# A change to a kernel

A Trainium2 kernel in Tile. Each change is traced through the code before it is run; then its result is given, and at the end why.

## The inputs

The reference program's inputs, by name, type and shape:

~~~text
x: float32 [4, 512, 512]
ctx_1024: float32 [4, 512, 256]
L0_attn_Wqkv_w: float32 [4096, 512]
L0_attn_Wqkv_b: float32 [4096]
L0_attn_lambda_q1: float32 [128]
L0_attn_lambda_k1: float32 [128]
L0_attn_lambda_q2: float32 [128]
L0_attn_lambda_k2: float32 [128]
L0_attn_subln_w: float32 [256]
L0_attn_out_w: float32 [512, 2048]
L0_attn_out_b: float32 [512]
L0_xattn_in_proj_w: float32 [512, 256]
L0_xattn_conv_w: float32 [512, 1, 4]
L0_xattn_conv_b: float32 [512]
L0_xattn_x_proj_w: float32 [48, 512]
L0_xattn_dt_proj_w: float32 [512, 16]
L0_xattn_dt_proj_b: float32 [512]
L0_xattn_A_log: float32 [512, 16]
L0_xattn_D: float32 [512]
L0_ffn_sw1: float32 [256, 512]
L0_ffn_swg: float32 [256, 512]
L0_ffn_sw2: float32 [512, 256]
L0_ffn_rw1: float32 [16, 256, 128]
L0_ffn_rwg: float32 [16, 256, 128]
L0_ffn_rw2: float32 [16, 128, 256]
L0_ffn_Wg: float32 [16, 512]
L0_ffn_Wdown: float32 [128, 512]
L0_ffn_Wup: float32 [512, 128]
L0_ffn_biases: float32 [16]
~~~

## The kernel

This version passes the check below. Lines that stand in the diff are not repeated here, as marked.

~~~python
import math
from contextlib import ExitStack
import concourse.bass as bass
import concourse.tile as tile
from concourse import mybir
from concourse.masks import make_causal_mask, make_identity
from concourse._compat import with_exitstack
F32 = mybir.dt.float32
AF = mybir.ActivationFunctionType
ALU = mybir.AluOpType
AX = mybir.AxisListType
PSUM = bass.MemoryType.PSUM
DRAM = bass.MemoryType.DRAM
P = 128
B, S, HID = 4, 512, 512
NT = S // P
NH, NG, HD = 8, 4, 128
LAMBDA_INIT = 0.8 - 0.6 * math.exp(-0.3 * 1)
EPS = 1e-5
CTX, DI, NST, DTR, KC = 256, 512, 16, 16, 4
# ... lines 21 to 34 stand in the diff
    tc: tile.TileContext,
    x, xT, ctxT,
    wqkvT, bqkv, bv, lam4, subln, owT, ob,
    inT, convw, convb, xpT, dtT, dtb, alog, dskip,
    sw1T, swgT, sw2T, rw1T, rwgT, rw2T, wgT, wdT, wuT, gbias,
    out,
):
    nc = tc.nc
# ... lines 43 to 50 stand in the diff
    make_identity(nc, ident)
    mhalf = const.tile([P, NT], F32, tag="mhalf", name="mhalf")
    nc.gpsimd.memset(mhalf, -0.5)
    one = const.tile([P, 1], F32, tag="one", name="one")
    nc.gpsimd.memset(one, 1.0)
# ... lines 56 to 343 stand in the diff
                nc.tensor.transpose(pt[:, i * P : (i + 1) * P], res[b][:, i, c * P : (c + 1) * P], ident)
            nc.scalar.copy(x2T[:, c, :], pt)
        pl = ps_m.tile([P, S], F32, tag="mm", name="ps_gate")
        for i in range(NT):
            for c in range(4):
                nc.tensor.matmul(
                    pl[:, i * NE : (i + 1) * NE], lhsT=x2T[:, c, i * P : (i + 1) * P], rhs=w_g[:, c, :],
                    start=(c == 0), stop=(c == 3),
                )
        pr = small.tile([P, NT, NE], F32, tag="pr", name="pr")
        nc.scalar.activation(pr.rearrange("p i e -> p (i e)"), pl[:, : NT * NE], AF.Sigmoid)
        sc = small.tile([P, NT, NE], F32, tag="sc", name="sc")
        nc.vector.tensor_tensor(sc, pr, gb.unsqueeze(1).to_broadcast([P, NT, NE]), ALU.add)
        m8 = small.tile([P, NT, 8], F32, tag="m8", name="m8")
        rp = small.tile([P, NT, NE], F32, tag="rp", name="rp")
        for i in range(NT):
            nc.vector.max(out=m8[:, i, :], in_=sc[:, i, :])
            nc.vector.match_replace(
                out=rp[:, i, :], in_to_replace=m8[:, i, :], in_values=sc[:, i, :], imm_value=-3e38
# ... lines 363 to 436 stand in the diff
        a = np.asarray(a).reshape(-1, P, *shape)
        return np.swapaxes(a, 0, 1)
    d = {
        "x": i["x"],
        "xT": np.swapaxes(i["x"], 1, 2),
        "ctxT": np.swapaxes(i["ctx_1024"], 1, 2),
        "wqkvT": i["L0_attn_Wqkv_w"].T,
        "bqkv": cols(i["L0_attn_Wqkv_b"]),
        "bv": i["L0_attn_Wqkv_b"][3072:],
        "lam4": np.concatenate([i[f"L0_attn_lambda_{n}"] for n in ("q1", "k1", "q2", "k2")]),
        "subln": cols(i["L0_attn_subln_w"]),
        "owT": i["L0_attn_out_w"].T,
        "ob": i["L0_attn_out_b"],
        "inT": i["L0_xattn_in_proj_w"].T,
        "convw": cols(i["L0_xattn_conv_w"], KC),
        "convb": cols(i["L0_xattn_conv_b"]),
        "xpT": i["L0_xattn_x_proj_w"].T,
        "dtT": i["L0_xattn_dt_proj_w"].T,
        "dtb": cols(i["L0_xattn_dt_proj_b"]),
        "alog": cols(i["L0_xattn_A_log"], NST),
        "dskip": cols(i["L0_xattn_D"]),
        "sw1T": i["L0_ffn_sw1"].T,
        "swgT": i["L0_ffn_swg"].T,
        "sw2T": i["L0_ffn_sw2"].T,
        "rw1T": i["L0_ffn_rw1"].transpose(2, 0, 1),
        "rwgT": i["L0_ffn_rwg"].transpose(2, 0, 1),
        "rw2T": i["L0_ffn_rw2"].reshape(NE, LAT, 2, P).transpose(3, 0, 2, 1),
        "wgT": i["L0_ffn_Wg"].T,
        "wdT": i["L0_ffn_Wdown"].T,
        "wuT": i["L0_ffn_Wup"].T,
        "gbias": i["L0_ffn_biases"],
    }
    return {k: np.ascontiguousarray(v) for k, v in d.items()}
def kernel(**inputs):
    import numpy as _np
    import concourse.bacc as _bacc
    from concourse.bass_utils import run_bass_kernel_spmd as _run
    nc = _bacc.Bacc("TRN2", target_bir_lowering=False, num_devices=1)
    arrays, args = {}, []
    for name, a in _layout({k: _np.asarray(v) for k, v in inputs.items()}).items():
        arrays[f"in_{name}_dram"] = a
        args.append(
            nc.dram_tensor(f"in_{name}_dram", a.shape, mybir.dt.from_np(a.dtype), kind="ExternalInput").ap()
        )
    args.append(nc.dram_tensor("out_0_dram", (B, S, HID), F32, kind="ExternalOutput").ap())
    with tile.TileContext(nc) as tc:
        decoder_kernel(tc, *args)
    r = _run(nc, [arrays], core_ids=[0])
    return r.results[0]["out_0_dram"]
~~~

## The check

Each version is built for the chip and then run in the instruction-level simulator with its race detector on. The run must end, and the outputs must be finite and agree with the reference within bounds. A version can fail by a data race, a semaphore race, a deadlock, NaN or inf, wrong values, a read of memory that it has not written, or a refusal by the build. The simulator fills memory that was never written with NaN and refuses most reads of bytes that still belong to an earlier tile. Tile gives a tile its slot at its first write; tiles of one tag take their slots in the order in which the code first writes them, while other ready work may be reordered; a deadlock over slots is found when the kernel is built. The race detector takes semaphore waits and drains, with what follows from them, as order. Queue order serves between TensorE's matmuls and transposes, except in the row-tile case below; on another engine it does not order a compute instruction's write after an earlier compute instruction's read, whatever the distance. It also counts as data races, when nothing orders them, two engines on one PSUM bank and 32-partition quadrant, reads included; two matmuls from different row tiles of one tiling mode into one bank and quadrant; and two Pool instructions in which different Q7 cores both read or both write the same 16 partitions, the cores being counted from each operand's start partition. A wait on an engine's compute instruction covers its earlier compute instructions. Most reads of SBUF or PSUM bytes last written under another tensor's name are refused, padding included.

## Change 1, to the kernel above

~~~diff
--- before.py
+++ after.py
@@ -21,14 +21,23 @@
 ND = DI // P
 LAT, FH, NE, SCALE = 128, 256, 16, 2.5
 NEG = -1e30
-def interleave(main, n_main, side, n_side):
-    done = 0
-    for k, _ in enumerate(main):
-        while done < n_side and done * n_main < (k + 1) * n_side:
+AHEAD = 1200
+PER_UNIT, PER_EXPERT = 54 / 160, 18 / 37
+def hurried(tc, steps, ahead):
+    while True:
+        with tc.high_priority(offset=ahead):
+            try:
+                next(steps)
+            except StopIteration:
+                return
+        yield
+def beside(main, side, per_main):
+    owed = 0.0
+    for _ in main:
+        owed += per_main
+        while owed >= 1:
             next(side, None)
-            done += 1
-    for _ in side:
-        pass
+            owed -= 1
 @with_exitstack
 def decoder_kernel(
     ctx: ExitStack,
@@ -43,8 +52,16 @@
     const = ctx.enter_context(tc.tile_pool(name="const", bufs=1))
     small = ctx.enter_context(tc.tile_pool(name="small", bufs=4))
     dram = ctx.enter_context(tc.tile_pool(name="scratch", bufs=1, space=DRAM))
-    def load(pool, shape, src, tag, bufs=None):
-        t = pool.tile(shape, F32, tag=tag, name=tag, bufs=bufs)
+    sp = ctx.enter_context(tc.tile_pool(name="scan", bufs=1))
+    wk_ = ctx.enter_context(tc.tile_pool(name="work", bufs=2))
+    wp = ctx.enter_context(tc.tile_pool(name="weights", bufs=1))
+    ps_s = ctx.enter_context(tc.tile_pool(name="ps_s", bufs=3, space=PSUM))
+    ps_t = ctx.enter_context(tc.tile_pool(name="ps_t", bufs=1, space=PSUM))
+    ps_o = ctx.enter_context(tc.tile_pool(name="ps_o", bufs=1, space=PSUM))
+    ps_m = ctx.enter_context(tc.tile_pool(name="ps_m", bufs=2, space=PSUM))
+    ps_x = ctx.enter_context(tc.tile_pool(name="ps_x", bufs=1, space=PSUM))
+    def load(pool, shape, src, tag, name=None, bufs=None):
+        t = pool.tile(shape, F32, tag=tag, name=name or tag, bufs=bufs)
         nc.sync.dma_start(out=t, in_=src)
         return t
     ident = const.tile([P, P], F32, tag="ident", name="ident")
@@ -56,288 +73,281 @@
     res = [const.tile([P, NT, HID], F32, tag=f"res{b}", name=f"res{b}") for b in range(B)]
     bc_d = [dram.tile([2, NST, S], F32, tag=f"bc{b}", name=f"bc_d{b}") for b in range(B)]
     y_d = [dram.tile([P, ND, S], F32, tag=f"y{b}", name=f"y_d{b}") for b in range(B)]
+    w_dr = [dram.tile([NE, S], F32, tag=f"w{b}", name=f"w_dr{b}") for b in range(B)]
+    das = [const.tile([P, 2, S], F32, tag=f"da{k}", name=f"da{k}") for k in range(3)]
+    for t in das:
+        nc.gpsimd.memset(t[:, 1, 0:1], 0.0)
     def layernorm(src, dst):
         st = small.tile([P, NT, 6], F32, tag="ln_st", name="ln_st")
         mv = small.tile([P, NT, 2], F32, tag="ln_mv", name="ln_mv")
         ve = small.tile([P, NT], F32, tag="ln_ve", name="ln_ve")
         rs = small.tile([P, NT], F32, tag="ln_rs", name="ln_rs")
+        nb = small.tile([P, NT], F32, tag="ln_nb", name="ln_nb")
         for i in range(NT):
             nc.vector.bn_stats(out=st[:, i, :], in_=src[:, i, :])
             nc.vector.bn_aggr(out=mv[:, i, :], in_=st[:, i, :])
         nc.vector.tensor_scalar(ve, mv[:, :, 1], EPS, None, ALU.add)
         nc.gpsimd.tensor_tensor(rs, ve, mhalf, ALU.pow)
-        for i in range(NT):
-            nc.vector.tensor_scalar(
-                dst[:, i, :], src[:, i, :], mv[:, i, 0:1], rs[:, i : i + 1], ALU.subtract, ALU.mult
+        nc.vector.scalar_tensor_tensor(nb, mv[:, :, 0], -1.0, rs, ALU.mult, ALU.mult)
+        for i in range(NT):
+            nc.scalar.activation(
+                dst[:, i, :], src[:, i, :], AF.Identity, bias=nb[:, i : i + 1], scale=rs[:, i : i + 1]
             )
-    with ExitStack() as st_a:
-        cA = st_a.enter_context(tc.tile_pool(name="cA", bufs=1))
-        wp = st_a.enter_context(tc.tile_pool(name="wA", bufs=1))
-        ap2 = st_a.enter_context(tc.tile_pool(name="attn", bufs=2))
-        mp = st_a.enter_context(tc.tile_pool(name="scan", bufs=1))
-        ps_s = st_a.enter_context(tc.tile_pool(name="ps_s", bufs=2, space=PSUM))
-        ps_t = st_a.enter_context(tc.tile_pool(name="ps_t", bufs=1, space=PSUM))
-        ps_o = st_a.enter_context(tc.tile_pool(name="ps_o", bufs=1, space=PSUM))
-        ps_m = st_a.enter_context(tc.tile_pool(name="ps_m", bufs=2, space=PSUM))
-        def load_group(g):
-            q = slice(g * 512, (g + 1) * 512)
-            k = slice(2048 + g * 256, 2048 + (g + 1) * 256)
-            v = slice(3072 + g * 256, 3072 + (g + 1) * 256)
-            wk = load(wp, [P, 4, 256], wqkvT[:, k].rearrange("(c p) n -> p c n", p=P), "wk")
-            wv = load(wp, [P, 4, 256], wqkvT[:, v].rearrange("(c p) n -> p c n", p=P), "wv")
-            wq = load(wp, [P, 4, 512], wqkvT[:, q].rearrange("(c p) n -> p c n", p=P), "wq")
-            ow = load(wp, [P, 4, HID], owT[g * 512 : (g + 1) * 512, :].rearrange("(c p) n -> p c n", p=P), "ow")
-            return wq, wk, wv, ow
-        def load_xT(b):
-            return load(ap2, [P, 4, S], xT[b].rearrange("(c p) t -> p c t", p=P), "xT")
-        bq = load(cA, [P, 32], bqkv, "bq")
-        w0 = load_group(0)
-        xT0 = load_xT(0)
-        w_in = load(cA, [P, 2, DI], inT.rearrange("(c p) n -> p c n", p=P), "w_in")
-        cw = load(cA, [P, ND, KC], convw, "cw")
-        cb = load(cA, [P, ND], convb, "cb")
-        w_xp = load(cA, [P, ND, 48], xpT.rearrange("(c p) n -> p c n", p=P), "w_xp")
-        w_dt = load(cA, [DTR, DI], dtT, "w_dt")
-        db = load(cA, [P, ND], dtb, "db")
-        dsk = load(cA, [P, ND], dskip, "dsk")
-        a_neg = load(cA, [P, ND, NST], alog, "a_neg")
-        nc.scalar.activation(a_neg, a_neg, AF.Exp)
-        nc.vector.tensor_scalar(a_neg, a_neg, -1.0, None, ALU.mult)
-        bvb = load(cA, [P, NG * 256], bv.partition_broadcast(P), "bvb")
-        obb = load(mp, [P, HID], ob.partition_broadcast(P), "row", bufs=4)
-        sub = load(cA, [P, 2], subln, "sub")
-        nc.vector.tensor_scalar(sub, sub, 1.0 - LAMBDA_INIT, None, ALU.mult)
-        lt = load(mp, [P, 4 * HD], lam4.partition_broadcast(P), "row", bufs=4)
-        lt = lt.rearrange("p (a c d) -> p a c d", a=2, c=2)
-        lp = mp.tile([P, 2, HD], F32, tag="row", name="lp", bufs=4)
-        ls = cA.tile([P, 2], F32, tag="ls", name="ls")
-        nlam = cA.tile([P, 1], F32, tag="nlam", name="nlam")
-        nc.vector.tensor_tensor(lp, lt[:, :, 0, :], lt[:, :, 1, :], ALU.mult)
-        nc.vector.tensor_reduce(ls, lp, AX.X, ALU.add)
-        nc.scalar.activation(ls, ls, AF.Exp)
-        nc.vector.tensor_tensor(nlam, ls[:, 1:2], ls[:, 0:1], ALU.subtract)
-        nc.vector.tensor_scalar(nlam, nlam, -LAMBDA_INIT, None, ALU.add)
-        mask = cA.tile([P, P], F32, tag="mask", name="mask")
-        make_causal_mask(nc, mask, NEG)
+    def load_qkv(g):
+        q = slice(g * 512, (g + 1) * 512)
+        k = slice(2048 + g * 256, 2048 + (g + 1) * 256)
+        v = slice(3072 + g * 256, 3072 + (g + 1) * 256)
+        wk = load(wp, [P, 4, 256], wqkvT[:, k].rearrange("(c p) n -> p c n", p=P), "wk")
+        wv = load(wp, [P, 4, 256], wqkvT[:, v].rearrange("(c p) n -> p c n", p=P), "wv")
+        wq = load(wp, [P, 4, 512], wqkvT[:, q].rearrange("(c p) n -> p c n", p=P), "wq")
+        return wq, wk, wv
+    def load_ow(g):
+        return load(wp, [P, 4, HID], owT[g * 512 : (g + 1) * 512, :].rearrange("(c p) n -> p c n", p=P), "ow")
+    def load_xT(b):
+        return load(wk_, [P, 4, S], xT[b].rearrange("(c p) t -> p c t", p=P), "t8", "xT", bufs=1)
+    xT0 = load_xT(0)
+    w0 = load_qkv(0)
+    bq = load(const, [P, 32], bqkv, "bq")
+    w_in = load(const, [P, 2, DI], inT.rearrange("(c p) n -> p c n", p=P), "w_in")
+    cw = load(const, [P, ND, KC], convw, "cw")
+    cb = load(const, [P, ND], convb, "cb")
+    cT0 = load(sp, [P, 2, S], ctxT[0].rearrange("(c p) t -> p c t", p=P), "pair", "cT", bufs=2)
+    bvb = load(const, [P, NG * 256], bv.partition_broadcast(P), "bvb")
+    w_xp = load(const, [P, ND, 48], xpT.rearrange("(c p) n -> p c n", p=P), "w_xp")
+    w_dt = load(const, [DTR, DI], dtT, "w_dt")
+    db = load(const, [P, ND], dtb, "db")
+    dsk = load(const, [P, ND], dskip, "dsk")
+    a_neg = load(const, [P, ND, NST], alog, "a_neg")
+    nc.scalar.activation(a_neg, a_neg, AF.Exp)
+    nc.vector.tensor_scalar(a_neg, a_neg, -1.0, None, ALU.mult)
+    sub = load(const, [P, 2], subln, "sub")
+    nc.vector.tensor_scalar(sub, sub, 1.0 - LAMBDA_INIT, None, ALU.mult)
+    lt = load(sp, [P, 4 * HD], lam4.partition_broadcast(P), "xm", "lt", bufs=2)
+    lt = lt.rearrange("p (a c d) -> p a c d", a=2, c=2)
+    lp = sp.tile([P, 2, HD], F32, tag="xm", name="lp", bufs=2)
+    ls = const.tile([P, 2], F32, tag="ls", name="ls")
+    nlam = const.tile([P, 1], F32, tag="nlam", name="nlam")
+    nc.vector.tensor_tensor(lp, lt[:, :, 0, :], lt[:, :, 1, :], ALU.mult)
+    nc.vector.tensor_reduce(ls, lp, AX.X, ALU.add)
+    nc.scalar.activation(ls, ls, AF.Exp)
+    nc.vector.tensor_tensor(nlam, ls[:, 1:2], ls[:, 0:1], ALU.subtract)
+    nc.vector.tensor_scalar(nlam, nlam, -LAMBDA_INIT, None, ALU.add)
+    mask = const.tile([P, S], F32, tag="mask", name="mask")
+    nc.gpsimd.memset(mask[:, : S - P], 0.0)
+    make_causal_mask(nc, mask[:, S - P :], NEG)
+    obb = load(wk_, [P, HID], ob.partition_broadcast(P), "pT", "obb")
+    for b in range(B):
+        nc.sync.dma_start(out=res[b], in_=x[b].rearrange("(i p) d -> p i d", p=P))
+        nc.gpsimd.tensor_tensor(res[b], res[b], obb.unsqueeze(1).to_broadcast([P, NT, HID]), ALU.add)
+    qk_scale = HD ** -0.5
+    def project_T(dst, w, n, xTb, col):
+        ps = ps_m.tile([P, S], F32, tag="mm", name="ps_qk")
+        for c in range(4):
+            nc.tensor.matmul(
+                ps, lhsT=w[:, c, n * P : (n + 1) * P], rhs=xTb[:, c, :], start=(c == 0), stop=(c == 3)
+            )
+        nc.scalar.activation(dst, ps, AF.Identity, bias=bq[:, col : col + 1])
+    def attention():
+        for g in range(NG):
+            wq, wk, wv = w0 if g == 0 else load_qkv(g)
+            ow = load_ow(g)
+            for b in range(B):
+                xTb = xT0 if g == 0 and b == 0 else load_xT(b)
+                kT = wk_.tile([P, 2, S], F32, tag="kT", name="kT")
+                for c in range(2):
+                    project_T(kT[:, c, :], wk, c, xTb, 16 + g * 2 + c)
+                v = wk_.tile([P, NT, 256], F32, tag="v", name="v")
+                for i in range(NT):
+                    ps = ps_m.tile([P, S], F32, tag="mm", name="ps_v")
+                    for c in range(4):
+                        nc.tensor.matmul(
+                            ps[:, :256], lhsT=xTb[:, c, i * P : (i + 1) * P], rhs=wv[:, c, :],
+                            start=(c == 0), stop=(c == 3),
+                        )
+                    nc.vector.tensor_tensor(
+                        v[:, i, :], ps[:, :256], bvb[:, g * 256 : (g + 1) * 256], ALU.add
+                    )
+                yield
+                qTs = []
+                for hh in range(2):
+                    qT = wk_.tile([P, 2, S], F32, tag="qT", name="qT")
+                    for c in range(2):
+                        project_T(qT[:, c, :], wq, hh * 2 + c, xTb, (g * 2 + hh) * 2 + c)
+                    qTs.append(qT)
+                oTs = []
+                for hh in range(2):
+                    qT = qTs[hh]
+                    o = wk_.tile([P, NT, 256], F32, tag="o", name="o")
+                    ms = small.tile([P, NT], F32, tag="ms", name="ms")
+                    for i in range(NT):
+                        w = (i + 1) * P
+                        nm = small.tile([P, 2], F32, tag="nm", name="nm")
+                        sm = small.tile([P, 2], F32, tag="sm", name="sm")
+                        e = wk_.tile([P, 2, S], F32, tag="e", name="e")
+                        for c in range(2):
+                            s = ps_s.tile([P, S], F32, tag="s", name="s")
+                            nc.tensor.matmul(
+                                s[:, :w], lhsT=qT[:, c, i * P : w], rhs=kT[:, c, :w], start=True, stop=True
+                            )
+                            nc.vector.tensor_tensor_reduce(
+                                out=e[:, c, :w], in0=s[:, :w], in1=mask[:, S - w :], scale=-qk_scale, scalar=3e38,
+                                op0=ALU.add, op1=ALU.min, accum_out=nm[:, c : c + 1],
+                            )
+                            nc.scalar.activation(
+                                e[:, c, :w], e[:, c, :w], AF.Exp, bias=nm[:, c : c + 1], scale=-1.0,
+                                accum_out=sm[:, c : c + 1],
+                            )
+                        rl = small.tile([P, 2], F32, tag="rl", name="rl")
+                        cf = small.tile([P, 1], F32, tag="cf", name="cf")
+                        nc.vector.reciprocal(rl, sm)
+                        nc.vector.scalar_tensor_tensor(
+                            cf, sm[:, 0:1], nlam, rl[:, 1:2], ALU.mult, ALU.mult
+                        )
+                        nc.vector.scalar_tensor_tensor(
+                            e[:, 0, :w], e[:, 1, :w], cf, e[:, 0, :w], ALU.mult, ALU.add
+                        )
+                        pt = ps_t.tile([P, S], F32, tag="tr", name="pt")
+                        for j in range(i + 1):
+                            nc.tensor.transpose(
+                                pt[:, j * P : (j + 1) * P], e[:, 0, j * P : (j + 1) * P], ident
+                            )
+                        pT = wk_.tile([P, S], F32, tag="pT", name="pT")
+                        nc.scalar.copy(pT[:, :w], pt[:, :w])
+                        po = ps_o.tile([P, 256], F32, tag="po", name="po")
+                        for j in range(i + 1):
+                            nc.tensor.matmul(
+                                po, lhsT=pT[:, j * P : (j + 1) * P], rhs=v[:, j, :],
+                                start=(j == 0), stop=(j == i),
+                            )
+                        nc.scalar.activation(o[:, i, :], po, AF.Copy, scale=rl[:, 0:1])
+                        sq = wk_.tile([P, 256], F32, tag="sq", name="sq", bufs=1)
+                        nc.scalar.activation(sq, o[:, i, :], AF.Square, accum_out=ms[:, i : i + 1])
+                        yield
+                    rs = small.tile([P, NT], F32, tag="rs", name="rs")
+                    nc.vector.tensor_scalar(ms, ms, 1.0 / 256, EPS, ALU.mult, ALU.add)
+                    nc.gpsimd.tensor_tensor(rs, ms, mhalf, ALU.pow)
+                    for i in range(NT):
+                        nc.scalar.activation(o[:, i, :], o[:, i, :], AF.Copy, scale=rs[:, i : i + 1])
+                    oT = wk_.tile([P, 2, S], F32, tag="oT", name="oT")
+                    for c in range(2):
+                        pt = ps_t.tile([P, S], F32, tag="tr", name="pt_o")
+                        for i in range(NT):
+                            nc.tensor.transpose(
+                                pt[:, i * P : (i + 1) * P], o[:, i, c * P : (c + 1) * P], ident
+                            )
+                        nc.scalar.activation(oT[:, c, :], pt, AF.Copy, scale=sub[:, c : c + 1])
+                    oTs.append(oT)
+                for i in range(NT):
+                    ps = ps_m.tile([P, HID], F32, tag="mm", name="ps_out")
+                    for c in range(4):
+                        nc.tensor.matmul(
+                            ps, lhsT=oTs[c // 2][:, c % 2, i * P : (i + 1) * P], rhs=ow[:, c, :],
+                            start=(c == 0), stop=(c == 3),
+                        )
+                    nc.vector.tensor_tensor(res[b][:, i, :], res[b][:, i, :], ps, ALU.add)
+                if g == NG - 1:
+                    layernorm(res[b], res[b])
+                yield
+    def scan():
+        turn = 0
         for b in range(B):
-            nc.sync.dma_start(out=res[b], in_=x[b].rearrange("(i p) d -> p i d", p=P))
-            nc.gpsimd.tensor_tensor(
-                res[b], res[b], obb.unsqueeze(1).to_broadcast([P, NT, HID]), ALU.add
+            cT = cT0 if b == 0 else load(
+                sp, [P, 2, S], ctxT[b].rearrange("(c p) t -> p c t", p=P), "pair", "cT", bufs=2
             )
-        qk_scale = HD ** -0.5
-        def project_T(dst, w, n, xTb, col):
-            ps = ps_m.tile([P, S], F32, tag="mm", name="ps_qk")
-            for c in range(4):
+            y = sp.tile([P, ND, S], F32, tag="y", name="y")
+            dt = sp.tile([P, ND, S], F32, tag="dt", name="dt")
+            du = sp.tile([P, ND, S], F32, tag="du", name="du")
+            for d in range(ND):
+                ps = ps_x.tile([P, S], F32, tag="x", name="ps_in")
+                for c in range(2):
+                    nc.tensor.matmul(
+                        ps, lhsT=w_in[:, c, d * P : (d + 1) * P], rhs=cT[:, c, :], start=(c == 0), stop=(c == 1)
+                    )
+                xm = sp.tile([P, S + KC - 1], F32, tag="xm", name="xm", bufs=2)
+                nc.gpsimd.memset(xm[:, : KC - 1], 0.0)
+                nc.scalar.copy(xm[:, KC - 1 :], ps)
+                cv = dt[:, d, :]
+                nc.vector.tensor_scalar(
+                    cv, xm[:, :S], cw[:, d, 0:1], cb[:, d : d + 1], ALU.mult, ALU.add
+                )
+                for k in range(1, KC):
+                    nc.vector.scalar_tensor_tensor(
+                        cv, xm[:, k : k + S], cw[:, d, k : k + 1], cv, ALU.mult, ALU.add
+                    )
+            yield
+            nc.scalar.activation(du, dt, AF.Sigmoid)
+            nc.gpsimd.tensor_tensor(y, dt, du, ALU.mult)
+            ps = ps_x.tile([P, S], F32, tag="x", name="ps_x")
+            for d in range(ND):
                 nc.tensor.matmul(
-                    ps, lhsT=w[:, c, n * P : (n + 1) * P], rhs=xTb[:, c, :], start=(c == 0), stop=(c == 3)
+                    ps[:48, :], lhsT=w_xp[:, d, :], rhs=y[:, d, :], start=(d == 0), stop=(d == ND - 1)
                 )
-            nc.scalar.activation(dst, ps, AF.Identity, bias=bq[:, col : col + 1])
-        def attention():
-            for g in range(NG):
-                wq, wk, wv, ow = w0 if g == 0 else load_group(g)
-                for b in range(B):
-                    xTb = xT0 if g == 0 and b == 0 else load_xT(b)
-                    kT = ap2.tile([P, 2, S], F32, tag="kT", name="kT")
-                    for c in range(2):
-                        project_T(kT[:, c, :], wk, c, xTb, 16 + g * 2 + c)
-                    v = ap2.tile([P, NT, 256], F32, tag="v", name="v")
-                    for i in range(NT):
-                        ps = ps_m.tile([P, S], F32, tag="mm", name="ps_v")
-                        for c in range(4):
-                            nc.tensor.matmul(
-                                ps[:, :256], lhsT=xTb[:, c, i * P : (i + 1) * P], rhs=wv[:, c, :],
-                                start=(c == 0), stop=(c == 3),
-                            )
-                        nc.vector.tensor_tensor(
-                            v[:, i, :], ps[:, :256], bvb[:, g * 256 : (g + 1) * 256], ALU.add
-                        )
-                    yield
-                    oTs = []
-                    for hh in range(2):
-                        qT = ap2.tile([P, 2, S], F32, tag="qT", name="qT")
-                        for c in range(2):
-                            project_T(qT[:, c, :], wq, hh * 2 + c, xTb, (g * 2 + hh) * 2 + c)
-                        o = ap2.tile([P, NT, 256], F32, tag="o", name="o")
-                        ms = small.tile([P, NT], F32, tag="ms", name="ms")
-                        for i in range(NT):
-                            w = (i + 1) * P
-                            s = ps_s.tile([P, 2, S], F32, tag="s", name="s")
-                            for c in range(2):
-                                nc.tensor.matmul(
-                                    s[:, c, :w], lhsT=qT[:, c, i * P : w], rhs=kT[:, c, :w], start=True, stop=True
-                                )
-                            nc.vector.tensor_tensor(
-                                s[:, :, i * P : w], s[:, :, i * P : w],
-                                mask.unsqueeze(1).to_broadcast([P, 2, P]), ALU.add,
-                            )
-                            nm = small.tile([P, 2], F32, tag="nm", name="nm")
-                            nc.vector.tensor_reduce(nm, s[:, :, :w], AX.X, ALU.max)
-                            nc.vector.tensor_scalar(nm, nm, -qk_scale, None, ALU.mult)
-                            e = ap2.tile([P, 2, S], F32, tag="e", name="e")
-                            sm = small.tile([P, 2], F32, tag="sm", name="sm")
-                            for c in range(2):
-                                nc.scalar.activation(
-                                    e[:, c, :w], s[:, c, :w], AF.Exp, bias=nm[:, c : c + 1], scale=qk_scale,
-                                    accum_out=sm[:, c : c + 1],
-                                )
-                            nc.vector.reciprocal(sm, sm)
-                            nc.vector.tensor_tensor(sm[:, 1:2], sm[:, 1:2], nlam, ALU.mult)
-                            nc.vector.tensor_scalar(e[:, 0, :w], e[:, 0, :w], sm[:, 0:1], None, ALU.mult)
-                            nc.vector.scalar_tensor_tensor(
-                                e[:, 0, :w], e[:, 1, :w], sm[:, 1:2], e[:, 0, :w], ALU.mult, ALU.add
-                            )
-                            pt = ps_t.tile([P, S], F32, tag="tr", name="pt")
-                            for j in range(i + 1):
-                                nc.tensor.transpose(
-                                    pt[:, j * P : (j + 1) * P], e[:, 0, j * P : (j + 1) * P], ident
-                                )
-                            pT = ap2.tile([P, S], F32, tag="pT", name="pT")
-                            nc.scalar.copy(pT[:, :w], pt[:, :w])
-                            po = ps_o.tile([P, 256], F32, tag="po", name="po")
-                            for j in range(i + 1):
-                                nc.tensor.matmul(
-                                    po, lhsT=pT[:, j * P : (j + 1) * P], rhs=v[:, j, :],
-                                    start=(j == 0), stop=(j == i),
-                                )
-                            nc.scalar.copy(o[:, i, :], po)
-                            sq = ap2.tile([P, 256], F32, tag="sq", name="sq")
-                            nc.scalar.activation(sq, o[:, i, :], AF.Square, accum_out=ms[:, i : i + 1])
-                            yield
-                        rs = small.tile([P, NT], F32, tag="rs", name="rs")
-                        nc.vector.tensor_scalar(ms, ms, 1.0 / 256, EPS, ALU.mult, ALU.add)
-                        nc.gpsimd.tensor_tensor(rs, ms, mhalf, ALU.pow)
-                        for i in range(NT):
-                            nc.vector.tensor_scalar(o[:, i, :], o[:, i, :], rs[:, i : i + 1], None, ALU.mult)
-                        oT = ap2.tile([P, 2, S], F32, tag="oT", name="oT", bufs=3)
-                        for c in range(2):
-                            pt = ps_t.tile([P, S], F32, tag="tr", name="pt_o")
-                            for i in range(NT):
-                                nc.tensor.transpose(
-                                    pt[:, i * P : (i + 1) * P], o[:, i, c * P : (c + 1) * P], ident
-                                )
-                            nc.scalar.activation(oT[:, c, :], pt, AF.Copy, scale=sub[:, c : c + 1])
-                        oTs.append(oT)
-                    for i in range(NT):
-                        ps = ps_m.tile([P, HID], F32, tag="mm", name="ps_out")
-                        for c in range(4):
-                            nc.tensor.matmul(
-                                ps, lhsT=oTs[c // 2][:, c % 2, i * P : (i + 1) * P], rhs=ow[:, c, :],
-                                start=(c == 0), stop=(c == 3),
-                            )
-                        nc.vector.tensor_tensor(res[b][:, i, :], res[b][:, i, :], ps, ALU.add)
-                    if g == NG - 1:
-                        layernorm(res[b], res[b])
-                    yield
-        def scan():
-            for b in range(B):
-                cT = load(mp, [P, 2, S], ctxT[b].rearrange("(c p) t -> p c t", p=P), "pair", bufs=2)
-                y = mp.tile([P, ND, S], F32, tag="y", name="y")
-                dt = mp.tile([P, ND, S], F32, tag="dt", name="dt")
-                du = mp.tile([P, ND, S], F32, tag="du", name="du")
-                for d in range(ND):
-                    ps = ps_m.tile([P, S], F32, tag="mm", name="ps_in")
-                    for c in range(2):
-                        nc.tensor.matmul(
-                            ps, lhsT=w_in[:, c, d * P : (d + 1) * P], rhs=cT[:, c, :], start=(c == 0), stop=(c == 1)
-                        )
-                    xm = mp.tile([P, S + KC - 1], F32, tag="xm", name="xm", bufs=2)
-                    nc.gpsimd.memset(xm[:, : KC - 1], 0.0)
-                    nc.scalar.copy(xm[:, KC - 1 :], ps)
-                    cv = dt[:, d, :]
-                    nc.vector.tensor_scalar(
-                        cv, xm[:, :S], cw[:, d, 0:1], cb[:, d : d + 1], ALU.mult, ALU.add
-                    )
-                    for k in range(1, KC):
-                        nc.vector.scalar_tensor_tensor(
-                            cv, xm[:, k : k + S], cw[:, d, k : k + 1], cv, ALU.mult, ALU.add
-                        )
+            xd = sp.tile([48, S], F32, tag="xd", name="xd")
+            nc.scalar.copy(xd, ps[:48, :])
+            nc.sync.dma_start(out=bc_d[b].rearrange("t n l -> (t n) l"), in_=xd[DTR:48, :])
+            yield
+            low = []
+            for d in range(ND):
+                ps = ps_x.tile([P, S], F32, tag="x", name="ps_dt")
+                nc.tensor.matmul(
+                    ps, lhsT=w_dt[:, d * P : (d + 1) * P], rhs=xd[:DTR, :], start=True, stop=True
+                )
+                t = du[:, d, :]
+                nc.scalar.activation(t, ps, AF.Abs, bias=db[:, d : d + 1])
+                nc.vector.tensor_scalar(dt[:, d, :], ps, db[:, d : d + 1], 0.0, ALU.add, ALU.max)
+                nc.scalar.activation(t, t, AF.Exp, scale=-1.0)
+                if d % 2 == 0:
+                    low.append(sp.tile([P, 2, S], F32, tag="h", name="lo", bufs=3))
+                lo = low[-1][:, d % 2, :]
+                nc.vector.tensor_scalar(lo, t, 1.0, -1.0, ALU.add, ALU.add)
+                nc.vector.tensor_tensor(lo, t, lo, ALU.subtract)
+            nc.scalar.activation(du, du, AF.Ln, bias=one)
+            for d in range(ND):
+                nc.gpsimd.tensor_tensor(du[:, d, :], du[:, d, :], low[d // 2][:, d % 2, :], ALU.add)
+                nc.gpsimd.tensor_tensor(dt[:, d, :], dt[:, d, :], du[:, d, :], ALU.add)
+                nc.gpsimd.tensor_tensor(du[:, d, :], dt[:, d, :], y[:, d, :], ALU.mult)
+                nc.vector.tensor_scalar(y[:, d, :], y[:, d, :], dsk[:, d : d + 1], None, ALU.mult)
+            for n in range(NST):
+                bc = sp.tile([P, 2, S], F32, tag="pair", name="bc", bufs=2)
+                nc.sync.dma_start(out=bc, in_=bc_d[b][:, n, :].partition_broadcast(P))
+                for d in range(0, ND, 2):
+                    h = sp.tile([P, 2, S], F32, tag="h", name="h", bufs=3)
+                    nc.vector.tensor_tensor(
+                        h, du[:, d : d + 2, :], bc[:, 0:1, :].to_broadcast([P, 2, S]), ALU.mult
+                    )
+                    da = das[turn % 3]
+                    turn += 1
+                    nc.scalar.activation(da[:, 0, :], dt[:, d, :], AF.Exp, scale=a_neg[:, d, n : n + 1])
+                    nc.scalar.activation(
+                        da[:, 1, 1:], dt[:, d + 1, 1:], AF.Exp, scale=a_neg[:, d + 1, n : n + 1]
+                    )
+                    hf = h.rearrange("p a t -> p (a t)")
+                    nc.vector.tensor_tensor_scan(
+                        hf, da.rearrange("p a t -> p (a t)"), hf, 0.0, ALU.mult, ALU.add
+                    )
+                    nc.vector.tensor_tensor(h, h, bc[:, 1:2, :].to_broadcast([P, 2, S]), ALU.mult)
+                    nc.vector.tensor_tensor(y[:, d : d + 2, :], y[:, d : d + 2, :], h, ALU.add)
                 yield
-                nc.scalar.activation(du, dt, AF.Sigmoid)
-                nc.gpsimd.tensor_tensor(y, dt, du, ALU.mult)
-                ps = ps_m.tile([P, S], F32, tag="mm", name="ps_x")
-                for d in range(ND):
-                    nc.tensor.matmul(
-                        ps[:48, :], lhsT=w_xp[:, d, :], rhs=y[:, d, :], start=(d == 0), stop=(d == ND - 1)
-                    )
-                xd = mp.tile([48, S], F32, tag="xd", name="xd")
-                nc.scalar.copy(xd, ps[:48, :])
-                nc.sync.dma_start(out=bc_d[b].rearrange("t n l -> (t n) l"), in_=xd[DTR:48, :])
-                yield
-                low = []
-                for d in range(ND):
-                    ps = ps_m.tile([P, S], F32, tag="mm", name="ps_dt")
-                    nc.tensor.matmul(
-                        ps, lhsT=w_dt[:, d * P : (d + 1) * P], rhs=xd[:DTR, :], start=True, stop=True
-                    )
-                    t = du[:, d, :]
-                    nc.scalar.activation(t, ps, AF.Abs, bias=db[:, d : d + 1])
-                    nc.vector.tensor_scalar(dt[:, d, :], ps, db[:, d : d + 1], 0.0, ALU.add, ALU.max)
-                    nc.scalar.activation(t, t, AF.Exp, scale=-1.0)
-                    lo = mp.tile([P, S], F32, tag="row", name="lo", bufs=4)
-                    nc.vector.tensor_scalar(lo, t, 1.0, -1.0, ALU.add, ALU.add)
-                    nc.vector.tensor_tensor(lo, t, lo, ALU.subtract)
-                    low.append(lo)
-                nc.scalar.activation(du, du, AF.Ln, bias=one)
-                for d in range(ND):
-                    nc.gpsimd.tensor_tensor(du[:, d, :], du[:, d, :], low[d], ALU.add)
-                    nc.gpsimd.tensor_tensor(dt[:, d, :], dt[:, d, :], du[:, d, :], ALU.add)
-                    nc.gpsimd.tensor_tensor(du[:, d, :], dt[:, d, :], y[:, d, :], ALU.mult)
-                    nc.vector.tensor_scalar(y[:, d, :], y[:, d, :], dsk[:, d : d + 1], None, ALU.mult)
-                for n in range(NST):
-                    bc = mp.tile([P, 2, S], F32, tag="pair", name="bc", bufs=2)
-                    nc.sync.dma_start(
-                        out=bc,
-                        in_=bc_d[b][:, n, :].partition_broadcast(P),
-                    )
-                    for d in range(0, ND, 2):
-                        h = mp.tile([P, 2, S], F32, tag="h", name="h", bufs=3)
-                        nc.vector.tensor_tensor(
-                            h, du[:, d : d + 2, :], bc[:, 0:1, :].to_broadcast([P, 2, S]), ALU.mult
-                        )
-                        for k in range(2):
-                            da = mp.tile([P, S], F32, tag="row", name="da", bufs=4)
-                            nc.scalar.activation(
-                                da, dt[:, d + k, :], AF.Exp, scale=a_neg[:, d + k, n : n + 1]
-                            )
-                            nc.vector.tensor_tensor_scan(h[:, k, :], da, h[:, k, :], 0.0, ALU.mult, ALU.add)
-                        nc.vector.tensor_tensor(h, h, bc[:, 1:2, :].to_broadcast([P, 2, S]), ALU.mult)
-                        nc.vector.tensor_tensor(y[:, d : d + 2, :], y[:, d : d + 2, :], h, ALU.add)
-                    yield
-                nc.sync.dma_start(out=y_d[b], in_=y)
-        interleave(attention(), NG * B * 10, scan(), B * (2 + NST))
-    fw = ctx.enter_context(tc.tile_pool(name="fw", bufs=1))
-    fp = ctx.enter_context(tc.tile_pool(name="ffn", bufs=2))
-    ps_t = ctx.enter_context(tc.tile_pool(name="ps_ft", bufs=2, space=PSUM))
-    ps_m = ctx.enter_context(tc.tile_pool(name="ps_fm", bufs=2, space=PSUM))
-    ps_g = ctx.enter_context(tc.tile_pool(name="ps_fg", bufs=3, space=PSUM))
-    ps_a = ctx.enter_context(tc.tile_pool(name="ps_fa", bufs=1, space=PSUM))
-    w_g = load(fw, [P, 4, NE], wgT.rearrange("(c p) n -> p c n", p=P), "w_g")
-    gb = load(fw, [P, NE], gbias.partition_broadcast(P), "gb")
-    w_d = load(fw, [P, 4, LAT], wdT.rearrange("(c p) n -> p c n", p=P), "w_d")
-    w_sg = load(fw, [P, 4, FH], swgT.rearrange("(c p) n -> p c n", p=P), "w_sg")
-    w_s1 = load(fw, [P, 4, FH], sw1T.rearrange("(c p) n -> p c n", p=P), "w_s1")
-    w_s2 = load(fw, [P, 2, HID], sw2T.rearrange("(c p) n -> p c n", p=P), "w_s2")
-    sel = fw.tile([NE, NE, P], F32, tag="sel", name="sel")
-    nc.vector.tensor_copy(sel, ident[:NE, :NE].unsqueeze(2).to_broadcast([NE, NE, P]))
+            nc.sync.dma_start(out=y_d[b], in_=y)
     def glu(pg, ph, dst):
-        r = fp.tile([P, S], F32, tag="relu", name="relu", bufs=3)
+        r = wk_.tile([P, S], F32, tag="e", name="relu")
         nc.scalar.activation(r, pg, AF.Relu)
-        nc.vector.scalar_tensor_tensor(r, pg, 0.0, r, ALU.max, ALU.mult)
+        nc.scalar.activation(r, r, AF.Square)
         nc.vector.tensor_tensor(dst, r, ph, ALU.mult)
     def prologue(b):
-        yb = fp.tile([P, ND, S], F32, tag="yb", name="yb")
-        nc.sync.dma_start(out=yb, in_=y_d[b])
-        sg = fp.tile([P, NT, HID], F32, tag="sg", name="sgx")
-        nc.scalar.activation(sg, res[b], AF.Sigmoid)
-        nc.gpsimd.tensor_tensor(sg, sg, res[b], ALU.mult)
-        nc.vector.tensor_tensor(yb, yb, sg, ALU.mult)
+        yb = load(wk_, [P, ND, S], y_d[b], "t8", "yb", bufs=1)
+        for i in range(NT):
+            sg = wk_.tile([P, HID], F32, tag="pT", name="sg")
+            nc.scalar.activation(sg, res[b][:, i, :], AF.Sigmoid)
+            nc.gpsimd.tensor_tensor(sg, sg, res[b][:, i, :], ALU.mult)
+            nc.vector.tensor_tensor(yb[:, i, :], yb[:, i, :], sg, ALU.mult)
         for i in range(NT):
             pt = ps_t.tile([P, HID], F32, tag="tr", name="pt_y")
             for d in range(ND):
                 nc.tensor.transpose(pt[:, d * P : (d + 1) * P], yb[:, d, i * P : (i + 1) * P], ident)
             nc.vector.tensor_tensor(res[b][:, i, :], res[b][:, i, :], pt, ALU.add)
         layernorm(res[b], res[b])
-        x2T = fp.tile([P, 4, S], F32, tag="x2T", name="x2T")
+        x2T = wk_.tile([P, 4, S], F32, tag="t8", name="x2T", bufs=1)
         for c in range(4):
             pt = ps_t.tile([P, S], F32, tag="tr", name="pt_x")
             for i in range(NT):
@@ -363,74 +373,89 @@
             )
         nc.vector.tensor_tensor(rp, rp, sc, ALU.not_equal)
         nc.vector.tensor_tensor(pr, pr, rp, ALU.mult)
-        sp = small.tile([P, NT], F32, tag="sp", name="sp")
-        nc.vector.tensor_reduce(sp, pr, AX.X, ALU.add)
-        nc.vector.reciprocal(sp, sp)
+        sp_ = small.tile([P, NT], F32, tag="sp", name="sp")
+        nc.vector.tensor_reduce(sp_, pr, AX.X, ALU.add)
+        nc.vector.reciprocal(sp_, sp_)
         nc.vector.scalar_tensor_tensor(
-            pr, pr, SCALE, sp.unsqueeze(2).to_broadcast([P, NT, NE]), ALU.mult, ALU.mult
+            pr, pr, SCALE, sp_.unsqueeze(2).to_broadcast([P, NT, NE]), ALU.mult, ALU.mult
         )
         pt = ps_t.tile([P, S], F32, tag="tr", name="pt_w")
         for i in range(NT):
             nc.tensor.transpose(pt[:NE, i * P : (i + 1) * P], pr[:, i, :], ident)
-        wT = fp.tile([NE, S], F32, tag="wT", name="wT")
-        nc.vector.tensor_copy(wT, pt[:NE, :])
+        wT = wk_.tile([NE, S], F32, tag="sq", name="wT", bufs=1)
+        nc.scalar.copy(wT, pt[:NE, :])
+        nc.sync.dma_start(out=w_dr[b], in_=wT)
         ps = ps_m.tile([P, S], F32, tag="mm", name="ps_lat")
         for c in range(4):
             nc.tensor.matmul(ps, lhsT=w_d[:, c, :], rhs=x2T[:, c, :], start=(c == 0), stop=(c == 3))
-        xl = fp.tile([P, S], F32, tag="xl", name="xl")
+        xl = wk_.tile([P, S], F32, tag="kT", name="xl")
         nc.scalar.copy(xl, ps)
-        sh = fp.tile([P, 2, S], F32, tag="sh", name="sh")
+        sh = wk_.tile([P, 2, S], F32, tag="v", name="sh")
         for k in range(2):
-            pg = ps_g.tile([P, S], F32, tag="gh", name="pg_s")
+            pg = ps_s.tile([P, S], F32, tag="s", name="pg_s")
             for c in range(4):
                 nc.tensor.matmul(
                     pg, lhsT=w_sg[:, c, k * P : (k + 1) * P], rhs=x2T[:, c, :], start=(c == 0), stop=(c == 3)
                 )
-            ph = ps_g.tile([P, S], F32, tag="gh", name="ph_s")
+            ph = ps_s.tile([P, S], F32, tag="s", name="ph_s")
             for c in range(4):
                 nc.tensor.matmul(
                     ph, lhsT=w_s1[:, c, k * P : (k + 1) * P], rhs=x2T[:, c, :], start=(c == 0), stop=(c == 3)
                 )
             glu(pg, ph, sh[:, k, :])
-        return wT, xl, sh
-    ahead = prologue(0)
-    w_u = load(fw, [P, HID], wuT, "w_u")
-    w_rg = load(fw, [P, NE, FH], rwgT, "w_rg")
-    w_r1 = load(fw, [P, NE, FH], rw1T, "w_r1")
-    w_r2 = load(fw, [P, NE, 2, LAT], rw2T, "w_r2")
-    for b in range(B):
-        wT, xl, sh = ahead
-        pa = ps_a.tile([P, S], F32, tag="pa", name="pa")
-        for e in range(NE):
-            if e == NE // 4 and b + 1 < B:
-                ahead = prologue(b + 1)
-            pw = ps_m.tile([P, S], F32, tag="mm", name="ps_w")
-            nc.tensor.matmul(pw, lhsT=sel[:, e, :], rhs=wT, start=True, stop=True)
-            xw = fp.tile([P, S], F32, tag="xw", name="xw", bufs=3)
-            nc.vector.tensor_tensor(xw, xl, pw, ALU.mult)
-            for k in range(2):
-                pg = ps_g.tile([P, S], F32, tag="gh", name="pg")
-                nc.tensor.matmul(pg, lhsT=w_rg[:, e, k * P : (k + 1) * P], rhs=xl, start=True, stop=True)
-                ph = ps_g.tile([P, S], F32, tag="gh", name="ph")
-                nc.tensor.matmul(ph, lhsT=w_r1[:, e, k * P : (k + 1) * P], rhs=xw, start=True, stop=True)
-                ht = fp.tile([P, S], F32, tag="ht", name="ht", bufs=3)
-                glu(pg, ph, ht)
-                nc.tensor.matmul(
-                    pa, lhsT=w_r2[:, e, k, :], rhs=ht,
-                    start=(e == 0 and k == 0), stop=(e == NE - 1 and k == 1),
-                )
-        aT = fp.tile([P, S], F32, tag="aT", name="aT")
-        nc.scalar.copy(aT, pa)
-        for i in range(NT):
-            po = ps_m.tile([P, HID], F32, tag="mm", name="ps_y")
-            for k in range(2):
-                nc.tensor.matmul(
-                    po, lhsT=sh[:, k, i * P : (i + 1) * P], rhs=w_s2[:, k, :], start=(k == 0), stop=False
-                )
-            nc.tensor.matmul(po, lhsT=aT[:, i * P : (i + 1) * P], rhs=w_u, start=False, stop=True)
-            nc.vector.tensor_tensor(res[b][:, i, :], res[b][:, i, :], po, ALU.add)
-        layernorm(res[b], res[b])
-        nc.sync.dma_start(out=out[b].rearrange("(i p) d -> p i d", p=P), in_=res[b])
+        return xl, sh
+    sc_steps = scan()
+    beside(hurried(tc, attention(), AHEAD), sc_steps, PER_UNIT)
+    w_g = load(wp, [P, 4, NE], wgT.rearrange("(c p) n -> p c n", p=P), "w_g")
+    gb = load(wp, [P, NE], gbias.partition_broadcast(P), "gb")
+    w_d = load(wp, [P, 4, LAT], wdT.rearrange("(c p) n -> p c n", p=P), "w_d")
+    w_sg = load(wp, [P, 4, FH], swgT.rearrange("(c p) n -> p c n", p=P), "wk", "w_sg")
+    w_s1 = load(wp, [P, 4, FH], sw1T.rearrange("(c p) n -> p c n", p=P), "wv", "w_s1")
+    w_s2 = load(wp, [P, 2, HID], sw2T.rearrange("(c p) n -> p c n", p=P), "wq", "w_s2")
+    w_u = load(wp, [P, HID], wuT, "ow", "w_u")
+    def feed():
+        ahead = prologue(0)
+        yield
+        for b in range(B):
+            xl, sh = ahead
+            pa = ps_o.tile([P, S], F32, tag="po", name="pa")
+            for e in range(NE):
+                if e == NE // 4 and b + 1 < B:
+                    ahead = prologue(b + 1)
+                w_e = wp.tile([P, 3, FH], F32, tag="w_e", name="w_e", bufs=2)
+                nc.sync.dma_start(out=w_e[:, 0, :], in_=rwgT[:, e, :])
+                nc.sync.dma_start(out=w_e[:, 1, :], in_=rw1T[:, e, :])
+                nc.sync.dma_start(out=w_e[:, 2, :].rearrange("p (k n) -> p k n", k=2), in_=rw2T[:, e, :, :])
+                wb = wk_.tile([P, S], F32, tag="qT", name="wb")
+                nc.sync.dma_start(out=wb, in_=w_dr[b][e, :].partition_broadcast(P))
+                xw = wk_.tile([P, S], F32, tag="oT", name="xw")
+                nc.gpsimd.tensor_tensor(xw, xl, wb, ALU.mult)
+                for k in range(2):
+                    pg = ps_s.tile([P, S], F32, tag="s", name="pg")
+                    nc.tensor.matmul(pg, lhsT=w_e[:, 0, k * P : (k + 1) * P], rhs=xl, start=True, stop=True)
+                    ph = ps_s.tile([P, S], F32, tag="s", name="ph")
+                    nc.tensor.matmul(ph, lhsT=w_e[:, 1, k * P : (k + 1) * P], rhs=xw, start=True, stop=True)
+                    ht = wk_.tile([P, S], F32, tag="o", name="ht")
+                    glu(pg, ph, ht)
+                    nc.tensor.matmul(
+                        pa, lhsT=w_e[:, 2, k * LAT : (k + 1) * LAT], rhs=ht,
+                        start=(e == 0 and k == 0), stop=(e == NE - 1 and k == 1),
+                    )
+                yield
+            aT = wk_.tile([P, S], F32, tag="pT", name="aT")
+            nc.scalar.copy(aT, pa)
+            for i in range(NT):
+                po = ps_m.tile([P, HID], F32, tag="mm", name="ps_y")
+                for k in range(2):
+                    nc.tensor.matmul(
+                        po, lhsT=sh[:, k, i * P : (i + 1) * P], rhs=w_s2[:, k, :], start=(k == 0), stop=False
+                    )
+                nc.tensor.matmul(po, lhsT=aT[:, i * P : (i + 1) * P], rhs=w_u, start=False, stop=True)
+                nc.vector.tensor_tensor(res[b][:, i, :], res[b][:, i, :], po, ALU.add)
+            layernorm(res[b], res[b])
+            nc.sync.dma_start(out=out[b].rearrange("(i p) d -> p i d", p=P), in_=res[b])
+            yield
+    beside(hurried(tc, feed(), AHEAD), sc_steps, PER_EXPERT)
 def _layout(i):
     import numpy as np
     def cols(a, *shape):
~~~

### Trace

1. Hunks in order.
 - `interleave` goes; `hurried` and `beside` arrive, with `AHEAD`, `PER_UNIT = 54/160` and `PER_EXPERT = 18/37`.
 - Pools become global: SBUF `scan`, `work`, `weights`; PSUM `ps_s` 3, `ps_t` 1, `ps_o` 1, `ps_m` 2, `ps_x` 1.
 - New DRAM tiles `w_dr` and three constant tiles `das`.
 - `layernorm` normalises on ScalarE with a new `nb`.
 - Attention: `mask` becomes [P, 512], a fused reduce is used, and softmax normalisation is deferred.
 - Scan: its own PSUM tag, `lo` in tag `h`, one scan over two channels.
 - FFN: tags of `work` and `weights` are reused, expert weights are streamed, `wb` is read from `w_dr`, and all of it becomes the generator `feed()`. The tail of `scan()` runs beside `feed()`.

2. PSUM: 3+1+1+2+1 = 8 banks, each tile at most 512 fp32. That is exactly the eight banks of the Trainium skill's PSUM page. It fits.

3. SBUF bytes per partition, with tiles rounded to 32.
 - const: ident 512, mhalf and one 64, res 32768, das 12288, bq 128, w_in 4096, cw and cb 96, bvb 4096, w_xp 768, w_dt 2048, db and dsk 64, a_neg 256, sub, ls and nlam 96, mask 2048. Total 59328.
 - scan: y, dt, du 24576, xm 4160, xd 2048, h 12288, pair 8192. Total 51264.
 - work: seven tags of 8192 (t8, kT, v, qT, o, e, oT) plus pT 4096 and sq 2048. Total 63488.
 - weights: 4096+4096+8192+8192+256+64+2048+6144 = 33088.
 - small: 1344 × 4 = 5376 for the printed tags.
 Sum 212544 against about 212,800. It fits by less than 300 bytes; a tag in an omitted line could alter this.

4. Fused score reduce. `scale=-qk_scale`, `op0=ALU.add`, `op1=ALU.min`: e is -qk(s+mask), and nm is its minimum, that is minus the scaled maximum. `AF.Exp, bias=nm, scale=-1.0` then gives exp(qk·s − max). For i=0, w=128 and `mask[:, 384:]` is the causal block; for i=3, w=512 gives zeros and then the block. Only one input is in PSUM. Correct.

5. Normalisation. cf = sm0·nlam/sm1, e0 + cf·e1, and later `scale=rl[:, 0:1]` gives e0/sm0 + nlam·e1/sm1. This equals the old result.

6. Does the joined scan leak channel d into d+1? `da[:, 1, 0:1]` is 0.0 from the memset, and the activation writes only `da[:, 1, 1:]`, so the state is multiplied by zero at column 512. All 1024 columns are written before the read. No leak.

7. Slots. Two `qT` live with bufs 2; two `oT` likewise. In the FFN `xl` (kT) and `sh` (v) hold batch b and b+1, two slots, and b+2 is written after b's tail. In t8, `yb` is last read before `x2T` is first written. `lo` takes two of the three h slots and is last read before the n loop needs all three. `pa` has ps_o to itself in the FFN. No cycle is seen.

8. `w_dr[b]` is written in `prologue(b)` by `nc.sync.dma_start(out=w_dr[b], in_=wT)` and read by experts of b, traced later. The writer comes first, and Tile supplies the wait.

9. `y_d[b]`: who writes it before `yb = load(wk_, [P, ND, S], y_d[b], ...)`? The old code drained the scan by `for _ in side: pass` before any FFN. Now the order hangs on counts.
 Scan yields per b: one after the convolution loop, one after `bc_d`, sixteen in the n loop, so 18. `nc.sync.dma_start(out=y_d[b], in_=y)` comes after the eighteenth yield, with no yield of its own. So call 18 stops short of the write: y_d[0] is written in call 19, y_d[1] in 37, y_d[2] in 55, y_d[3] in 73.

10. Calls during attention. Each (g, b) yields 1 + 8 + 1 = 10, so 160 units. 160 × 54/160 = 54 calls at most; rounding in `owed` could only make it 53. y_d[0] and y_d[1] are out; y_d[2] is not.

11. Calls during `feed()`. Unit 1 is prologue(0), and each b gives 16 expert units and a tail, 17. `beside` runs the main unit first and the side calls after it.
 - prologue(1) is in unit 1+5 = 6: y_d[1] is already written.
 - prologue(2) is in unit 1+17+5 = 23. After 22 units, 22·18/37 = 10.7, ten calls, up to call 64. Call 55 is included.
 - prologue(3) is in unit 1+34+5 = 40. After 39 units, 39·18/37 = 18.97, eighteen calls, up to call 72.
 Call 72 stops at the yield of n=15 for b=3. Call 73, which holds the write of y_d[3], comes only after unit 40 (40·18/37 = 19.46).

12. Could anything else close this? `next(side, None)` does not run on to the end, and `hurried` passes units one for one. The only writer of `y_d[3]` is that DMA. The read is therefore traced one call before its write, so no read-after-write dependency exists; the later write would instead be ordered after the read. The Trainium skill's DMA page leaves ordering of a dependent DMA to a semaphore wait, and none is generated here toward this read.

13. The remaining change: `glu` by Relu then Square is relu², same as before. GpSimd operands (`xl`, `wb`, `xw`, `sg`) are all SBUF. These hold.

14. Weighing. Step 11's fault does not depend on the schedule: `prologue(3)` loads 8 KiB per partition from a DRAM tile that no traced instruction has written. The forecast is a refused read of unwritten memory (G). If it were let through, NaN would follow in `res[3]`; a refusal by the builder for a tile read before its first write is the other possibility.

Verdict before the run: it reads memory that it has not written, or goes out of bounds (chance of passing: 4 in 100).

### Result

The version produced NaN or inf.

~~~text
NonfiniteError: y_d3_107 has 262144 nan elements, 100%
~~~

## Trying a fix

Steps 9 to 12 found this fault: the message's `y_d3_107` is the DRAM tile `y_d[3]`, and its 262144 elements, 100%, are the whole 128 × 4 × 512 tile. `PER_EXPERT = 18 / 37` sets the shortfall; a faster rate keeps the overlap.

~~~diff
--- before.py
+++ after.py
@@ -23,5 +23,5 @@
 NEG = -1e30
 AHEAD = 1200
-PER_UNIT, PER_EXPERT = 54 / 160, 18 / 37
+PER_UNIT, PER_EXPERT = 54 / 160, 20 / 37
 def hurried(tc, steps, ahead):
     while True:
~~~

Before unit 40, 39 units now give 39 · 20/37 = 21.08, so 21 side calls. With 54 calls from attention, or 53 if `owed` rounds down, the total is 75 or 74, past the needed 73. Tile then sees the write of `y_d[3]` first and orders the read. No tile is added, and the scan has its own tags and PSUM bank. The risk left is a race or wrong value that the NaN stop hid. Chance of passing: 84 in 100.

The patched version passed the check.

The run confirms that the calls suffice and that no NaN, race or wrong value lay behind the fault; the patched version was not run on a chip. The patch cures the fault, giving up about four `feed()` units of overlap. Moving the `y_d[b]` write before the last `yield` of the batch would put the write of `y_d[3]` in call 72. At the old rate that suffices only if attention gives all 54 calls, since 54 + 18 = 72; with 53 it would still come too late. "The scan has its own tags" is too broad: `lt` and `lp` also use tag `xm`, at setup.

## Why change 1 failed

Two facts decide the case: `next(side, None)` advances the scan by one step only, and Tile orders a read after a write only when the write is traced first. The NaN fill is the simulator's.

A chip would be harmed too (not run): the load reads whatever the DRAM scratch holds, and nothing waits for the right data. The earlier kernel was protected by `for _ in side: pass`, which drained the scan before any FFN code.

The trace in hindsight. The cause was right; the form of the failure was not the first named. Steps 9 to 11 decided it, and their counts hold. The space sum of 212544 bytes also recounts.

Step 14 expected "a refused read of unwritten memory", but the run was reported as NaN. The same step kept NaN as a fallback but put it "in `res[3]`", while the message names the DRAM tile. The build had already settled the doubt in step 3, and the patched version's pass bears out steps 4 to 8. Step 3's caution about "an omitted line" was needless: every line left out of the listing stands in the diff, so its total is complete. No second fault showed.

To carry over. Where a paced generator replaces one that is drained, count the `next` calls made before each consumer and compare with the call that holds the producer's write, which here lies one step past the batch's last `yield`.
